# A change to a kernel

A Trainium2 kernel in raw Bass. Each change is traced through the code before it is run; then its result is given, and at the end why.

## The inputs

From the reference program:

~~~python
kernel_name = 'mk_prb_d1_jaxref_r8_a6d265'
~~~

The reference program's inputs, by name, type and shape:

~~~text
L0_attn_x: float32 [16, 256, 128]
L0_attn_Wq: float32 [128, 128]
L0_attn_bq: float32 [128]
L0_attn_Wl: float32 [128, 32]
L0_attn_bl: float32 [32]
L0_attn_Wk: float32 [32, 128]
L0_attn_bk: float32 [128]
L0_attn_Wv: float32 [32, 128]
L0_attn_bv: float32 [128]
L0_attn_Wo: float32 [128, 128]
L0_attn_bo: float32 [128]
L0_ffn_Wq: float32 [128, 256]
L0_ffn_bq: float32 [256]
L0_ffn_bn_gamma: float32 [32]
L0_ffn_bn_beta: float32 [32]
L0_ffn_sub_key0: float32 [32, 16]
L0_ffn_sub_key1: float32 [32, 16]
L0_ffn_expert_down: float32 [128, 128]
L0_ffn_expert_up: float32 [128, 128]
~~~

## The kernel

This version passes the check below. Parts that the changes do not touch are left out, as marked.

~~~python
from contextlib import ExitStack
import numpy as np
import concourse.bass as bass
from concourse import mybir
F32 = mybir.dt.float32
BF16 = mybir.dt.bfloat16
ALU = mybir.AluOpType
ACT = mybir.ActivationFunctionType
AX = mybir.AxisListType.X
P = 128
NEG = -1.0e20
C_ID, C_AVG, C_GRP = 0, 128, 256
# ... lines 13 to 22 left out
def program(nc, x, Wq, bq, Wl, bl, Wk, bk, Wv, bv, Wo, bo,
            fWq, fbq, gamma, beta, key0, key1, down, up, const, scratch, out):
    B, S, D = x.shape
    T = B * S
    NT = T // P
    CH = 512
    NC = T // CH
    TC = CH // P
    BT = S // P
    L = Wl.shape[1]
    H, DH = 16, 8
    NPAIR = H // 2
    SCALE = float(DH) ** -0.5
    VC = DH + 1
    VT = 2 * H * VC
    FH, FQ = 8, 32
    G = 2 * FH
    NK = 32
    TOP = 4
    KP = NK + TOP
    E = down.shape[0]
    TERMS = 6
    ROWS = TERMS * DH
# ... lines 46 to 48 left out
    RING = 4
    LAG = 11
# ... lines 51 to 54 left out
    with ctx:
# ... lines 56 to 60 left out
        ident = cst[:, C_ID:C_ID + P]
        ident_b = ident.bitcast(BF16).rearrange("p (n a) -> p n a", a=2)[:, :, 1]
# ... lines 63 to 66 left out
        wo_sb = sb("wo_sb", [P, D])
# ... lines 68 to 70 left out
        vecs = sb("vecs", [P, 10])
# ... lines 72 to 75 left out
        kblk = sb("kblk", [P, 8, NK])
        x_sb = sb("x_sb", [P, NT, D])
        xnT = sb("xnT", [P, T])
        gT = xnT
        st6 = sb("st6", [P, NT, 6]); mv = sb("mv", [P, NT, 2])
        ve = sb("ve", [P, NT]); sd = sb("sd", [P, NT]); rs = sb('rs', [P, NT])
        nm = ve
        eps = sb("eps", [P, 1])
        vhat = sb("vhat", [P, VC + NT * VT])
# ... lines 85 to 87 left out
        fqT = sb("fqT", [P, 2, T])
        rn_t = sb("rn_t", [P, CH]); rn = sb("rn", [P, NT, G])
        QS = sb("QS", [P, RING, NPAIR, S], BF16)
        KS = sb("KS", [P, RING, NPAIR, S], BF16)
        negm = sb("negm", [P, 2, BT, 2, NPAIR])
        mpart = sb("mpart", [P, BT, 2, 2, NPAIR], BF16)
        mT = sb("mT", [2 * H, S], BF16)
        Eb = sb("Eb", [P, 4, 2 * BT * S])
        xn_sb = Eb[:, 0, :].rearrange("p (a t d) -> p a t d", a=2, t=TC)
        sq = [Eb[:, 1 - i, :].rearrange("p (r n) -> p r n", r=2) for i in range(2)]
        q32 = Eb[:, 2, :].rearrange("p (r n) -> p r n", r=2)
        r32 = Eb[:, 3, :].rearrange("p (r n) -> p r n", r=2)
        Osb = sb("Osb", [P, 2, S])
        rden = sb("rden", [P, BT * H]); on = sb("on", [P, BT, D]); onT = sb("onT", [P, S])
        ysb = sb("ysb", [P, 2, BT, D])
        NH = BT * FH
        s_sb = sb("s_sb", [P, NH, 2, KP]); r_sb = sb("r_sb", [P, NH, KP])
        top8 = sb("top8", [P, NH, 2, 8]); top4 = sb("top4", [P, NH, 8])
        ZW = NK + 3 * TOP
        z_sb = sb("z_sb", [P, NH, ZW])
        den = sb("den", [P, NH, 2]); dinv = sb("dinv", [P, NH, 2])
        cmp = sb("cmp", [P, NH, TOP, TOP]); cm2 = sb("cm2", [P, NH, TOP, 2])
        ties = sb("ties", [P, NH, 6]); rank = sb("rank", [P, 4, NH, TOP])
        p0 = sb("p0", [P, NH, TOP]); p0s = sb("p0s", [P, NH, 2]); p0r = sb("p0r", [P, 3, NH])
# ... lines 112 to 117 stand in the diff
        psO, psM = bank[0][:, :], bank[1][:, :]
        psX = [psO, SI[1][:, 512:1024]]
        psQ, psK, psV = SJ[:, 0:512], SJ[:, 512:1024], SI[1][:, 0:512]
        psW = psQ
# ... lines 122 to 130 stand in the diff
            "ba bb bc bd bn dve_step "
            "ff sq n2 n2c n2r n2s rnT rn g g_ev "
            "si mx mh ms mt mt_ev mrow "
            "sj ex pv o_ev ct rd on onp onT "
            "fs fs_ev t8 t4 mr z ze es fd fe "
            "cmp c2 tie rk sel p0 ps p1 p2 dd fa rest "
            "pr last_pr wt wg y fin st0 st1 xb").split()
        s = {n: sem("s_" + n) for n in names}
        s_x = [sem(f"s_x{c}") for c in range(NC)]
        s_load = [sem(f"s_load{i}") for i in range(RING)]
        VSPLIT = 5
# ... lines 142 to 148 stand in the diff
            return col(v).unsqueeze(0).to_broadcast([4, FQ, 1])
        W0LOADS = [(cst[:, :], const), (wl_sb[:, :], Wl), (wkv_in[:, 0, :], Wk), (wkv_in[:, 1, :], Wv),
                   (vecs[0:L, 6:7], col(bl))]
        WLOADS = [(fwq_sb[:, :], fWq), (wq_sb[:, :], Wq), (vecs[:, 0:1], col(bq)), (vecs[:, 1:2], col(bk)),
                  (vecs[:, 7:8], col(bv)), (vecs[:, 4:5], col(fbq[0:P])), (vecs[:, 5:6], col(fbq[P:2 * P]))]
        W2LOADS = [(vecs[:, 2:3], four(gamma)), (vecs[:, 3:4], four(beta)),
                   (wo_sb[:, :], Wo), (down_sb[:, :], down), (up_sb[:, :], up),
                   (keys[:, 0, :], key0), (keys[:, 1, :], key1),
                   (bo_sb[:, :], bo.rearrange("(a n) -> a n", a=1).to_broadcast([P, D]))]
        NW0, NW, NW2 = (16 * len(w) for w in (W0LOADS, WLOADS, W2LOADS))
        NSPILL = 2 * PARTS
        NLOAD = 2 * sum(len(runs) for runs in RUNS)
        @block.sync
        def _(sp):
            for c in range(NC):
                sp.dma_start(x_sb[:, TC * c:TC * (c + 1), :], xt[:, TC * c:TC * (c + 1), :]).then_inc(s_x[c], 16)
                if c == 0:
                    for dst, src in W0LOADS:
                        sp.dma_start(dst, src).then_inc(s["w0"], 16)
                if c == 1:
                    for dst, src in WLOADS:
                        sp.dma_start(dst, src).then_inc(s["w"], 16)
            for dst, src in W2LOADS:
                sp.dma_start(dst, src).then_inc(s["w2"], 16)
            for e in range(2):
                r0 = 64 * e + ROWS
                ones = KS[r0:r0 + 2, :, :, :].rearrange("p a r n -> p (a r n)").bitcast(F32)
                sp.dma_start(ones.rearrange("p (a n) -> p a n", n=32),
                             const[0:2, C_ONE:C_END].unsqueeze(1).to_broadcast([2, RING * NPAIR * S // 64, 32])).then_inc(s["kone"], 16)
# ... lines 178 to 186 left out
            def load(b, e):
# ... lines 188 to 191 left out
                for t, dst in ((0, QS[:, b % RING]), (1, KS[:, b % RING])):
                    for term, part, length in RUNS[t]:
                        r0 = 64 * e + DH * term
                        src = scratch[t, c, NPAIR * e:NPAIR * (e + 1), part:part + length].rearrange("r a d n -> (a d) r n")
# ... lines 196 to 219 left out
        def _(act):
            A = nc.scalar.activation
            def first_part(c, t):
                nm = "qk"[t]
# ... lines 224 to 227 left out
            def second_part(c, t):
                nm = "qk"[t]
# ... lines 230 to 279 left out
            for slot in range(NSLOT):
                k = slot % 8
                if FILTER <= slot < FILTER + NC:
# ... lines 283 to 288 left out
                    A(sq[c % 2], fqT[:, :, c * CH:(c + 1) * CH], ACT.Square,
                      bias=bnv[:, 8:9], scale=bnv[:, 7:8]).then_inc(s["sq"], 1)
# ... lines 291 to 313 left out
                if k == 7 and 0 <= ba < B:
                    act.wait_ge(s["onp"], ba + 1)
                    if ba >= 1:
                        act.wait_ge(s["y"], ba)
                    A(onT[:, :], psM[:, 0:S], ACT.Identity, bias=vecs[:, 9:10]).then_inc(s["onT"], 1)
                by = (slot - LAG - 13) // 8
                if k == 0 and 0 <= by < B:
                    act.wait_ge(s["y"], by + 1)
                    if by >= 2:
                        act.wait_ge(s[f"st{by % 2}"], 16 * (by // 2))
                    A(ysb[:, by % 2, :, :].rearrange("p t d -> p (t d)"), psM[:, 0:S], ACT.Copy).then_inc(s["fin"], 1)
                n = slot - LAG
                if 0 <= n < NPAIR * B:
                    act.wait_ge(s["sj"], n + 1)
                    if n >= 4:
                        act.wait_ge(s["pv"], (n - 4) // 2 + 1)
                    elif n == 0:
# ... lines 331 to 333 left out
                    A(Eb[:, n % 4, :], SJ[:, :], ACT.Exp).then_inc(s["ex"], 1)
                if k == 0 and 0 <= b < B:
                    act.wait_ge(s["mt"], b + 1)
                    if b >= 1:
                        act.wait_ge(s["mrow"], 32 * b)
                    A(mT[:, :], psM[0:2 * H, 0:S], ACT.Copy).then_inc(s["mt_ev"], 1)
                if k == 6 and slot < NPAIR * B:
                    fb = fqT[:, :, slot // 8 * S:(slot // 8 + 1) * S]
                    A(fb, fb, ACT.Identity, bias=bnv[:, 8:9], scale=bnv[:, 7:8]).then_inc(s["ff"], 1)
                if slot == FILTER + NC:
                    act.wait_ge(s["n2r"], NC // 2)
                    A(rn_t[:, :], rn_t[:, :], ACT.Sqrt).then_inc(s["n2s"], 1)
# ... lines 346 to 351 stand in the diff
            turn = nc.tensor.transpose
            def project_qk(c):
                xc = xnT[:, c * CH:(c + 1) * CH]
                pe.wait_ge(s["xnT"], c + 1)
                if c >= 1:
                    pe.wait_ge(s["q_ev"], c)
                mm(psQ, wq_sb[:, :], xc, start=True, stop=True).then_inc(s["q"], 1)
                if c >= 1:
                    pe.wait_ge(s["k_ev"], c)
                mm(psK, wkv[:, 0, :], xc, start=True, stop=True).then_inc(s["k"], 1)
            def project_f(c):
                for r in range(2):
# ... lines 364 to 366 left out
                    mm(psF[i % 3], fwq_sb[:, r * P:(r + 1) * P], xnT[:, c * CH:(c + 1) * CH],
                       start=True, stop=True).then_inc(s["f"], 1)
            def project_v(c):
                xc = xnT[:, c * CH:(c + 1) * CH]
                if c >= 1:
                    pe.wait_ge(s["v_ev"], c)
                for t in range(TC):
                    last = mm(psV[:, t * P:(t + 1) * P], xc[:, t * P:(t + 1) * P], wkv[:, 1, :], start=True, stop=True)
                last.then_inc(s["v"], 1)
            def turn_x(c):
                pe.wait_ge(s["xn"], c + 1)
                if c >= 2:
                    pe.wait_ge(s["xnT"], c - 1)
                for t in range(TC):
                    last = turn(psX[c % 2][:, t * P:(t + 1) * P], xn_sb[:, c % 2, t, :], ident)
                last.then_inc(s["xT"], 1)
            pe.wait_ge(s["w0"], NW0)
# ... lines 384 to 407 left out
            pe.wait_ge(s["xnT"], NC)
# ... lines 409 to 412 left out
            pe.wait_ge(s["w2"], NW2)
            mm(psX[1][:, 0:E], down_sb[:, :], ident, start=True, stop=True).then_inc(s["dT"], 1)
            def si(n):
                b, pr = n // NPAIR, n % NPAIR
                if pr == 0:
                    pe.wait_ge(s_load[b % RING], 16 * NLOAD * (b // RING + 1))
                if n == 0:
                    pe.wait_ge(s["f_ev"], 2 * NC)
                elif n == 1:
                    pe.wait_ge(s["v_ev"], NC)
                    pe.wait_ge(s["downT"], 1)
                else:
                    pe.wait_ge(s["mx"], n - 1)
                for t in range(BT):
                    for e in range(2):
                        r = slice(64 * e, 64 * e + ROWS)
                        last = mm(SI[n % 2][:, (e * BT + t) * S:(e * BT + t + 1) * S],
                                  QS[r, b % RING, pr, t * P:(t + 1) * P], KS[r, b % RING, pr, :], start=True, stop=True)
                last.then_inc(s["si"], 1)
            def norms(c):
                pe.wait_ge(s["sq"], c + 1)
                if c >= 2 and c % 2 == 0:
                    pe.wait_ge(s["n2c"], c // 2)
                for r in range(2):
                    at = C_GRP + 120 - G * (c % 2) - 8 * r
                    for j in range(TC):
                        last = mm(psN[32 * j:32 * j + 32, (c // 2) * P:(c // 2 + 1) * P], cst[:, at:at + 32],
# ... lines 440 to 445 stand in the diff
                if slot == 0:
                    bn_variance()
                if slot == FILTER + NC + 1:
                    pe.wait_ge(s["n2s"], 1)
                    for t in range(NC // 2):
# ... lines 451 to 492 stand in the diff
                    norms(slot - FILTER)
                c = slot
                if c < NC:
                    if c >= 2:
                        pe.wait_ge(s["g_ev"], c - 1)
                    else:
                        pe.wait_ge(s["q_ev"], NC)
                        pe.wait_ge(s["k_ev"], NC)
                        pe.wait_ge(s["downT"], 1)
                    mm(psG[c % 2], downT[:, :], xnT[:, c * CH:(c + 1) * CH], start=True, stop=True).then_inc(s["g"], 1)
                if slot == 3:
                    pe.wait_ge(s["krep"], 1)
                    mm(psM[:, 0:NK], keys_rep[:, :, :, :].rearrange("k h a d -> k (h a d)"), cst[0:NK, 0:NK],
# ... lines 506 to 572 stand in the diff
            step = [0]
            V.memset(eps[:, :], LN_EPS).then_inc(s["eps"], 1)
            V.memset(vhat[:, VC + VSPLIT * TC * VT:], 0.0).then_inc(s["vzero2"], 1)
            dve.wait_ge(s["vzero2"], 1)
            V.memset(v_tiles(VSPLIT, NC)[:, :, DH:VC], 1.0).then_inc(s["vone"], 1)
            def chain(i):
                step[0] += 1
                i.then_inc(s["dve_step"], 1)
                dve.wait_ge(s["dve_step"], step[0])
            def q_ev(c):
                dve.wait_ge(s["q"], c + 1)
                if c == 0:
                    dve.wait_ge(s["w"], NW)
# ... lines 586 to 588 left out
                V.tensor_scalar(q32[:, 0, :], psQ, vecs[:, 0:1], SCALE, ALU.add, ALU.mult).then_inc(s["q_ev"], 1)
            def k_ev(c):
# ... lines 591 to 594 left out
                V.tensor_scalar(q32[:, 1, :], psK, vecs[:, 8:9], None, ALU.add).then_inc(s["k_ev"], 1)
            def v_rows(c):
                dve.wait_ge(s["v"], c + 1)
                if c == 0:
                    dve.wait_ge(s["vone"], 2)
                V.tensor_copy(v_tiles(c, c + 1)[:, :, 0:DH], psV.rearrange("p (n v) -> p n v", v=DH)).then_inc(s["v_ev"], 1)
# ... lines 601 to 618 left out
                V.tensor_copy(xnT[:, c * CH:(c + 1) * CH], psX[c % 2]).then_inc(s["xnT"], 1)
# ... lines 620 to 679 left out
            for slot in range(NSLOT):
                k = slot % 8
                b = slot // 8 - 1
                if slot < NPAIR * B:
                    bb, pr = slot // NPAIR, slot % NPAIR
# ... lines 685 to 687 left out
                    V.tensor_reduce(negm[:, bb % 2, :, :, pr].rearrange("p t e -> p e t"),
                                    SI[slot % 2][:, :].rearrange("p (e t j) -> p e t j", e=2, j=S),
                                    axis=AX, op=ALU.max, negate=True).then_inc(s["mx"], 1)
# ... lines 691 to 696 left out
                    V.tensor_tensor(wgT[:, :], psM[:, 0:S], gT[:, b * S:(b + 1) * S], ALU.mult).then_inc(s["wg"], 1)
                b = (slot - LAG - 10) // 8
                if k == 5 and 0 <= b < B:
                    dve.wait_ge(s["ct"], b + 1)
                    ct = psM.rearrange("p (c r) -> p c r", r=32)[:, :, 0:2 * VC].rearrange("p c (u v) -> p c u v", u=2)
# ... lines 702 to 715 left out
                if slot == FILTER + NC + 1:
# ... lines 717 to 720 left out
                    last.then_inc(s["rn"], 1)
                if k in (2, 3) and 0 <= b < B:
                    t = k - 2
                    dve.wait_ge(s["fs_ev"], 2 * b + t + 1)
                    if b >= 1:
                        dve.wait_ge(s["sel"], b)
                        dve.wait_ge(s["t4"], 2 * b)
                    for h in range(FH * t, FH * (t + 1)):
                        for a in range(2):
                            last = V.max(top8[:, h, a, :], s_sb[:, h, a, 0:NK])
                    last.then_inc(s["t8"], 1)
                if k == 6 and 0 <= b < B:
                    dve.wait_ge(s["ze"], b + 1)
                    if b >= 1:
                        dve.wait_ge(s["fa"], b)
                        dve.wait_ge(s["rest"], b)
                    V.tensor_reduce(den[:, :, :], z_sb[:, :, NK + TOP:ZW].rearrange("p h (a k) -> p h a k", a=2),
                                    axis=AX, op=ALU.add).then_inc(s["fd"], 1)
                    dve.wait_ge(s["fd"], b + 1)
                    V.reciprocal(dinv[:, :, :], den[:, :, :]).then_inc(s["fe"], 1)
                if k in (4, 5, 6, 7) and 0 <= b < B:
                    quarter = k - 4
                    t = quarter // 2
                    dve.wait_ge(s["t4"], 2 * b + t + 1)
                    if b >= 1:
                        dve.wait_ge(s["pr"], 4 * b - 2 * (1 - t))
                    for h in range(NH // 4 * quarter, NH // 4 * (quarter + 1)):
                        last = V.match_replace(r_sb[:, h, :], top4[:, h, :], s_sb[:, h, 1, :], NEG)
                    last.then_inc(s["mr"], 1)
                b = slot // 8 - 2
                if k == 0 and 0 <= b < B:
                    dve.wait_ge(s["ze"], b + 1)
# ... lines 753 to 769 stand in the diff
            TT = V.tensor_tensor
            V.memset(vhat[:, 0:VC + VSPLIT * TC * VT], 0.0).then_inc(s["vzero"], 1)
            pool.wait_ge(s["vzero"], 1)
            V.memset(v_tiles(0, VSPLIT)[:, :, DH:VC], 1.0).then_inc(s["vone"], 1)
            V.memset(s_sb[:, :, :, NK:KP], NEG)
            V.memset(top4[:, :, TOP:8], NEG).then_inc(s["pad"], 1)
            def residues(c):
                for t, nm in enumerate(("q", "k")):
                    pool.wait_ge(s["hi_" + nm], c + 1)
                    if c >= 1:
                        pool.wait_ge(s["lo_" + nm], c)
                        pool.wait_ge(s["mid_" + nm], c)
                    TT(r32[:, t, :], q32[:, t, :], parts[:, c % 2, t, 0, :], ALU.subtract).then_inc(s["r_" + nm], 1)
                pool.wait_ge(s["mid_q"], c + 1)
                TT(parts[:, c % 2, 0, 2, :], r32[:, 0, :], parts[:, c % 2, 0, 1, :], ALU.subtract).then_inc(s["lo_q"], 1)
                pool.wait_ge(s["mid_k"], c + 1)
                TT(parts[:, c % 2, 1, 2, :], r32[:, 1, :], parts[:, c % 2, 1, 1, :], ALU.subtract).then_inc(s["lo_k"], 1)
            for c in range(NC):
                residues(c)
                if c == 2:
                    pool.wait_ge(s["w2"], NW2)
                    TT(keys_sq[:, :, :], keys[:, :, :], keys[:, :, :], ALU.mult).then_inc(s["kn1"], 1)
# ... lines 792 to 794 left out
                if c == 6:
                    pool.wait_ge(s["kn5"], 1)
                    for h in range(4):
                        last = TT(keys_rep[:, h, :, :], keys[:, :, :],
                                  keys_n[:, :, 0:1].to_broadcast([NK, 2, 16]), ALU.mult)
                    last.then_inc(s["krep"], 1)
            for slot in range(NSLOT):
# ... lines 802 to 809 left out
                if k in (2, 3) and 0 <= b < B:
                    t = k - 2
                    hs = slice(FH * t, FH * (t + 1))
# ... lines 813 to 815 left out
                    V.tensor_copy(top4[:, hs, 0:TOP], top8[:, hs, 1, 0:TOP]).then_inc(s["t4"], 1)
                if k == 3 and 0 <= b < B:
# ... lines 818 to 824 left out
                    rb = rn[:, BT * b:BT * (b + 1), :].rearrange("p t (h a) -> p (t h) a", a=2)
# ... lines 826 to 831 left out
                    first = s_sb[:, :, 0, 0:TOP]
                    best = top8[:, :, 0, 0:TOP]
# ... lines 834 to 839 left out
                    V.tensor_scalar(cmp[:, :, :, :], cmp[:, :, :, :], 0.0, None, ALU.is_gt).then_inc(s["cmp"], 1)
                    pool.wait_ge(s["tie"], 2 * b + 1)
                    V.tensor_scalar(ties[:, :, :], ties[:, :, :], 0.0, None, ALU.is_equal).then_inc(s["tie"], 1)
# ... lines 843 to 845 left out
                    TT(rank[:, 0, :, :], cm2[:, :, :, 0], cm2[:, :, :, 1], ALU.add).then_inc(s["rk"], 1)
                    pool.wait_ge(s["tie"], 2 * b + 2)
                    for i, (lo, n, at) in enumerate(((1, 3, 0), (2, 2, 3), (3, 1, 5))):
                        pool.wait_ge(s["rk"], 4 * b + i + 1)
                        TT(rank[:, 0, :, lo:TOP], rank[:, 0, :, lo:TOP], ties[:, :, at:at + n], ALU.add).then_inc(s["rk"], 1)
                    pool.wait_ge(s["rk"], 4 * b + 4)
                    V.tensor_scalar(rank[:, 1, :, :], rank[:, 0, :, :], float(TOP), None, ALU.is_lt).then_inc(s["sel"], 1)
                if k == 6 and 0 <= b < B:
                    pool.wait_ge(s["ze"], b + 1)
                    pool.wait_ge(s["sel"], b + 1)
                    TT(p0[:, :, :], rank[:, 1, :, :], z_sb[:, :, NK:NK + TOP], ALU.mult).then_inc(s["p0"], 1)
                    pool.wait_ge(s["p0"], b + 1)
                    TT(p0s[:, :, :], p0[:, :, 0:2], p0[:, :, 2:4], ALU.add).then_inc(s["ps"], 1)
                    pool.wait_ge(s["ps"], b + 1)
                    TT(p0r[:, 0, :], p0s[:, :, 0], p0s[:, :, 1], ALU.add).then_inc(s["p1"], 1)
                    pool.wait_ge(s["fe"], b + 1)
                    TT(dd[:, :], dinv[:, :, 0], dinv[:, :, 1], ALU.mult).then_inc(s["dd"], 1)
                    pool.wait_ge(s["p1"], b + 1)
                    TT(p0r[:, 1, :], den[:, :, 0], p0r[:, 0, :], ALU.subtract).then_inc(s["p2"], 1)
                    pool.wait_ge(s["dd"], b + 1)
                    TT(a0[:, :, :], p0[:, :, :], dd[:, :].unsqueeze(2).to_broadcast([P, NH, TOP]), ALU.mult)\
                        .then_inc(s["fa"], 1)
                    pool.wait_ge(s["p2"], b + 1)
                    TT(p0r[:, 2, :], p0r[:, 1, :], dinv[:, :, 0], ALU.mult).then_inc(s["rest"], 1)
                bm = slot // 8
                if k == 7 and bm < B:
                    pool.wait_ge(s["mx"], NPAIR * (bm + 1))
                    if bm >= 1:
                        pool.wait_ge(s["mt"], bm)
                    most = negm[:, bm % 2, :, :, :]
                    V.tensor_copy(mpart[:, :, :, 0, :], most).then_inc(s["mh"], 1)
# ... lines 877 to 883 stand in the diff
                    if b >= 1:
                        pool.wait_ge(s["wt"], 2 * b - 1 + t)
                    hs = slice(FH * t, FH * (t + 1))
                    TT(prod[:, t, :, :, :], r_sb[:, hs, 0:NK].unsqueeze(2).to_broadcast([P, FH, TOP, NK]),
                       a0[:, hs, :].unsqueeze(3).to_broadcast([P, FH, TOP, NK]), ALU.mult).then_inc(s["pr"], 1)
                    pool.wait_ge(s["pr"], 4 * b + 2 * t + 1)
# ... lines 890 to 895 stand in the diff
BY_HEAD = ("L0_attn_Wq", "L0_attn_bq", "L0_attn_Wk", "L0_attn_bk")
def head_order(a):
    return a.reshape(-1, 2, 2, 2, 2, 8).transpose(0, 3, 1, 4, 2, 5).reshape(a.shape)
def kernel(**inputs):
    import concourse.bacc as bacc
    from concourse.bass_utils import run_bass_kernel_spmd
    nc = bacc.Bacc("TRN2", target_bir_lowering=False, num_devices=1)
    arrays, args = {}, []
    for name in NAMES:
        a = np.asarray(inputs[name])
        a = np.ascontiguousarray(head_order(a) if name in BY_HEAD else a)
        arrays[name] = a
# ... lines 908 to 915 left out
~~~

## The check

Each version is built for the chip and then run in the instruction-level simulator with its race detector on. The run must end, and the outputs must be finite and agree with the reference within bounds. A version can fail by a data race, a semaphore race, a deadlock, NaN or inf, wrong values, a read of memory that it has not written, or a refusal by the build. The simulator fills memory that was never written with NaN and refuses most reads of bytes that still belong to an earlier tile.

## Change 1, to the kernel above

~~~diff
--- before.py
+++ after.py
@@ -112,6 +112,8 @@
         dd = sb("dd", [P, NH]); a0 = sb("a0", [P, NH, TOP])
         prod = sb("prod", [P, BT, FH, TOP, NK])
         wgT = sb("wgT", [P, S])
+        s_last = fqT[:, 0, 0:NH * 2 * KP].rearrange("p (h a k) -> p h a k", a=2, k=KP)
+        wgT_last = fqT[:, 1, 0:S]
         SI = [ctx.enter_context(nc.psum_tensor(f"SI{i}", [P, 1024], F32)) for i in range(2)]
         SJ = ctx.enter_context(nc.psum_tensor("SJ", [P, 1024], F32))
         bank = [ctx.enter_context(nc.psum_tensor(f"bank{i}", [P, 512], F32)) for i in range(2)]
@@ -122,9 +124,12 @@
         psF = [SI[0][:, 0:512], SI[0][:, 512:1024], psM]
         psN = psO
         psG = [SJ[:, 0:512], SJ[:, 512:1024]]
+        psS = [SI[0][:, 0:512], SI[0][:, 512:1024]]
+        psT, psC, psP = SI[0][:, 0:S], SI[1][:, 0:512], SI[0][:, 512:512 + S]
+        psY = SJ[:, :].rearrange("p (t z) -> p t z", t=2)[:, :, 0:D]
         FILTER = 2
         names = (
-            "w0 w w2 eps stats aggr std rstd nm xn xT xnT vzero vzero2 vone kone pad "
+            "w0 w w2 eps stats aggr std rstd nm xn xT xnT vzero vzero2 vone kone pad pad2 "
             "wl wl_ev wkv wkv_ev q q_ev k k_ev v v_ev f f_ev f_st "
             "hi_q hi_k r_q r_k mid_q mid_k lo_q lo_k spill0 spill1 "
             "kn1 kn2 kn3 kn4 kn5 krep kmm kblk dT downT "
@@ -142,7 +147,11 @@
         def v_tiles(c0, c1):
             return vhat[:, VC + c0 * TC * VT:VC + c1 * TC * VT].rearrange("p (n v) -> p n v", v=2 * VC)
         block = ctx.enter_context(nc.Block())
-        NSLOT = NPAIR * B + LAG + 6
+        NSLOT = NPAIR * B
+        N0 = NSLOT - LAG
+        LB = B - 1
+        def second(n):
+            return SJ if n <= N0 else (SJ, SI[1], SI[0])[(n - N0) % 3]
         def col(v):
             return v.rearrange("(p a) -> p a", a=1)
         def four(v):
@@ -346,6 +355,53 @@
                 if k == 5 and 0 <= b < B:
                     act.wait_ge(s["z"], b + 1)
                     A(z_sb[:, :, :], z_sb[:, :, :], ACT.Exp).then_inc(s["ze"], 1)
+            def weights(n):
+                act.wait_ge(s["sj"], n + 1)
+                act.wait_ge(s["pv"], (n - 4) // 2 + 1)
+                A(Eb[:, n % 4, :], second(n)[:, :], ACT.Exp).then_inc(s["ex"], 1)
+            def last_scores(t):
+                act.wait_ge(s["fs"], 2 * LB + t + 1)
+                A(s_last[:, FH * t:FH * (t + 1), :, 0:NK].rearrange("p h a k -> p (h a) k"),
+                  psS[t].rearrange("p (g k) -> p g k", k=NK), ACT.Copy).then_inc(s["fs_ev"], 1)
+            def outputs(q):
+                act.wait_ge(s["pv"], 2 * q + 2)
+                act.wait_ge(s["ct"], q // 2)
+                A(Osb[:, q % 2, :], psO[:, (q % 2) * S:(q % 2 + 1) * S], ACT.Copy).then_inc(s["o_ev"], 1)
+            def heads_turned(b, src):
+                act.wait_ge(s["onp"], b + 1)
+                act.wait_ge(s["y"], b)
+                A(onT[:, :], src, ACT.Identity, bias=vecs[:, 9:10]).then_inc(s["onT"], 1)
+            def finished(b, src):
+                act.wait_ge(s["y"], b + 1)
+                act.wait_ge(s[f"st{b % 2}"], 16 * (b // 2))
+                A(ysb[:, b % 2, :, :], src, ACT.Copy).then_inc(s["fin"], 1)
+            in_bank = psM[:, 0:S].rearrange("p (t d) -> p t d", d=D)
+            finished(LB - 2, in_bank)
+            act.wait_ge(s["pad2"], 1)
+            last_scores(0)
+            weights(N0)
+            act.wait_ge(s["mt"], B)
+            act.wait_ge(s["mrow"], 32 * LB)
+            A(mT[:, :], psM[0:2 * H, 0:S], ACT.Copy).then_inc(s["mt_ev"], 1)
+            last_scores(1)
+            weights(N0 + 1)
+            outputs(2 * LB - 2)
+            for n in range(N0 + 2, N0 + 5):
+                weights(n)
+            outputs(2 * LB - 1)
+            weights(N0 + 5)
+            act.wait_ge(s["z"], B)
+            A(z_sb[:, :, :], z_sb[:, :, :], ACT.Exp).then_inc(s["ze"], 1)
+            for n in range(N0 + 6, N0 + 9):
+                weights(n)
+            outputs(2 * LB)
+            weights(N0 + 9)
+            heads_turned(LB - 1, psM[:, 0:S])
+            weights(N0 + 10)
+            finished(LB - 1, in_bank)
+            outputs(2 * LB + 1)
+            heads_turned(LB, psP)
+            finished(LB, psY)
         @block.tensor
         def _(pe):
             mm = nc.tensor.matmul
@@ -440,6 +496,84 @@
                                   sq[c % 2][:, r, j * P:(j + 1) * P], start=(c % 2 + r == 0), stop=(c % 2 + r == 2),
                                   tile_position=(0, 32 * j), skip_group_check=True)
                 last.then_inc(s["n2"], 1)
+            def sj(n):
+                b, pr = n // NPAIR, n % NPAIR
+                if pr == 0:
+                    pe.wait_ge(s["mrow"], 32 * (b + 1))
+                if n == 0:
+                    pe.wait_ge(s["kone"], 32)
+                    pe.wait_ge(s["g_ev"], NC)
+                elif n <= N0:
+                    pe.wait_ge(s["ex"], n)
+                elif n == N0 + 1:
+                    pe.wait_ge(s["mx"], NSLOT)
+                elif n == N0 + 2:
+                    pe.wait_ge(s["fs_ev"], 2 * B)
+                else:
+                    pe.wait_ge(s["ex"], n - 2)
+                for t in range(BT):
+                    for e in range(2):
+                        r = slice(64 * e, 64 * e + ROWS + 2)
+                        last = mm(second(n)[:, (e * BT + t) * S:(e * BT + t + 1) * S],
+                                  KS[r, b % RING, pr, t * P:(t + 1) * P],
+                                  QS[r, b % RING, pr, :], start=True, stop=True)
+                last.then_inc(s["sj"], 1)
+            def values(g):
+                b = g // 4
+                pe.wait_ge(s["ex"], 2 * g + 2)
+                q, u = g // 2, g % 2
+                if g == 0:
+                    pe.wait_ge(s["rn"], 1)
+                    pe.wait_ge(s["v_ev"], NC)
+                elif q >= 2 and u == 0:
+                    pe.wait_ge(s["o_ev"], q if 2 * g >= N0 - 1 else q - 1)
+                for t in range(BT):
+                    for c in range(4):
+                        h = 8 * (q % 2) + 2 * c + u
+                        v0 = VC + (BT * b + t) * VT + 2 * VC * h - VC * u
+                        e0 = ((c % 2) * BT + t) * S
+                        last = mm(psO[32 * c:32 * c + 2 * VC, (q % 2) * S:(q % 2 + 1) * S], vhat[:, v0:v0 + 2 * VC],
+                                  Eb[:, (2 * g + c // 2) % 4, e0:e0 + S], start=(u + t == 0), stop=(u + t == BT),
+                                  tile_position=(0, 32 * c), skip_group_check=True)
+                last.then_inc(s["pv"], 1)
+            def turn_maxima(b):
+                pe.wait_ge(s["ms"], b + 1)
+                if b >= 2:
+                    pe.wait_ge(s["fin"], b - 1)
+                for t in range(BT):
+                    last = mm(psM[0:2 * H, t * P:(t + 1) * P], mpart[:, t, :, :, :].rearrange("p e a r -> p (e a r)"),
+                              ident_b, start=True, stop=True)
+                last.then_inc(s["mt"], 1)
+            def scores(b, t, dst):
+                tok = (BT * b + t) * P
+                for r in range(2):
+                    last = mm(dst[:, 256 * r:256 * (r + 1)], fqT[:, r, tok:tok + P],
+                              kblk[:, :, :].rearrange("p g k -> p (g k)"), start=True, stop=True)
+                last.then_inc(s["fs"], 1)
+            def turn_products(t, dst):
+                for h in range(FH):
+                    last = mm(dst[:, t * P:(t + 1) * P], prod[:, t, h, :, :].rearrange("p i j -> p (i j)"), ident,
+                              start=(h == 0), stop=(h == FH - 1), is_transpose=True)
+                last.then_inc(s["wt"], 1)
+            def turn_outputs(b, dst):
+                pe.wait_ge(s["o_ev"], 2 * (b + 1))
+                pe.wait_ge(s["wg"], b + 1)
+                for t in range(BT):
+                    for q in range(2):
+                        last = turn(dst[:, (2 * t + q) * P:(2 * t + q + 1) * P], Osb[:, q, t * P:(t + 1) * P], ident)
+                last.then_inc(s["ct"], 1)
+            def turn_heads(b, dst):
+                pe.wait_ge(s["on"], b + 1)
+                for t in range(BT):
+                    last = turn(dst[:, t * P:(t + 1) * P], on[:, t, :], ident)
+                last.then_inc(s["onp"], 1)
+            def finish(b):
+                pe.wait_ge(s["onT"], b + 1)
+                for t in range(BT):
+                    mm(psM[:, t * D:(t + 1) * D], onT[:, t * P:(t + 1) * P], wo_sb[:, :], start=True, stop=False)
+                    mm(psM[:, t * D:(t + 1) * D], wgT[:, t * P:(t + 1) * P], up_sb[:, :], start=False, stop=False)
+                    last = mm(psM[:, t * D:(t + 1) * D], ident, x_sb[:, BT * b + t, :], start=False, stop=True)
+                last.then_inc(s["y"], 1)
             si(0)
             for slot in range(NSLOT):
                 k = slot % 8
@@ -451,42 +585,11 @@
                         last = turn(psN[:, t * P:(t + 1) * P], rn_t[:, t * P:(t + 1) * P], ident)
                     last.then_inc(s["rnT"], 1)
                 n = slot - LAG
-                if 0 <= n < NPAIR * B:
-                    b, pr = n // NPAIR, n % NPAIR
-                    if pr == 0:
-                        pe.wait_ge(s["mrow"], 32 * (b + 1))
-                    if n >= 1:
-                        pe.wait_ge(s["ex"], n)
-                    else:
-                        pe.wait_ge(s["kone"], 32)
-                        pe.wait_ge(s["g_ev"], NC)
-                    for t in range(BT):
-                        for e in range(2):
-                            r = slice(64 * e, 64 * e + ROWS + 2)
-                            last = mm(SJ[:, (e * BT + t) * S:(e * BT + t + 1) * S],
-                                      KS[r, b % RING, pr, t * P:(t + 1) * P],
-                                      QS[r, b % RING, pr, :], start=True, stop=True)
-                    last.then_inc(s["sj"], 1)
+                if n >= 0:
+                    sj(n)
                 m = slot - LAG - 3
-                if m >= 0 and m % 2 == 0 and m // 2 < 4 * B:
-                    g = m // 2
-                    b = g // 4
-                    pe.wait_ge(s["ex"], 2 * g + 2)
-                    q, u = g // 2, g % 2
-                    if g == 0:
-                        pe.wait_ge(s["rn"], 1)
-                        pe.wait_ge(s["v_ev"], NC)
-                    elif q >= 2 and u == 0:
-                        pe.wait_ge(s["o_ev"], q - 1)
-                    for t in range(BT):
-                        for c in range(4):
-                            h = 8 * (q % 2) + 2 * c + u
-                            v0 = VC + (BT * b + t) * VT + 2 * VC * h - VC * u
-                            e0 = ((c % 2) * BT + t) * S
-                            last = mm(psO[32 * c:32 * c + 2 * VC, (q % 2) * S:(q % 2 + 1) * S], vhat[:, v0:v0 + 2 * VC],
-                                      Eb[:, (2 * g + c // 2) % 4, e0:e0 + S], start=(u + t == 0), stop=(u + t == BT),
-                                      tile_position=(0, 32 * c), skip_group_check=True)
-                    last.then_inc(s["pv"], 1)
+                if m >= 0 and m % 2 == 0:
+                    values(m // 2)
                 if slot < NPAIR * B - 1:
                     si(slot + 1)
                 if FILTER <= slot < FILTER + NC:
@@ -506,67 +609,79 @@
                        start=True, stop=True).then_inc(s["kmm"], 1)
                 b = slot // 8 - 1
                 if k == 0 and 0 <= b < B:
-                    pe.wait_ge(s["ms"], b + 1)
-                    if b >= 2:
-                        pe.wait_ge(s["fin"], b - 1)
-                    for t in range(BT):
-                        last = mm(psM[0:2 * H, t * P:(t + 1) * P], mpart[:, t, :, :, :].rearrange("p e a r -> p (e a r)"),
-                                  ident_b, start=True, stop=True)
-                    last.then_inc(s["mt"], 1)
+                    turn_maxima(b)
                 if k in (1, 2) and 0 <= b < B:
-                    t = k - 1
-                    if b == 0 and t == 0:
+                    if b == 0 and k == 1:
                         pe.wait_ge(s["kblk"], 1)
-                    if t == 0:
+                    if k == 1:
                         pe.wait_ge(s["mt_ev"], b + 1)
                         pe.wait_ge(s["ff"], b + 1)
                     else:
                         pe.wait_ge(s["fs_ev"], 2 * b + 1)
-                    tok = (BT * b + t) * P
-                    for r in range(2):
-                        last = mm(psM[:, 256 * r:256 * (r + 1)], fqT[:, r, tok:tok + P],
-                                  kblk[:, :, :].rearrange("p g k -> p (g k)"), start=True, stop=True)
-                    last.then_inc(s["fs"], 1)
+                    scores(b, k - 1, psM)
                 b = (slot - LAG - 8) // 8
                 if k in (3, 4) and 0 <= b < B:
                     t = k - 3
-                    if b < B - 1 or t == 0:
-                        pe.wait_ge(s["pr"], 4 * b + 2 * t + 2)
-                    else:
-                        pe.wait_ge(s["last_pr"], 2)
+                    pe.wait_ge(s["pr"], 4 * b + 2 * t + 2)
                     if t == 0:
-                        if b + 1 < B:
-                            pe.wait_ge(s["fs_ev"], 2 * (b + 2))
-                        else:
-                            pe.wait_ge(s["fin"], b)
-                    for h in range(FH):
-                        last = mm(psM[:, t * P:(t + 1) * P], prod[:, t, h, :, :].rearrange("p i j -> p (i j)"), ident,
-                                  start=(h == 0), stop=(h == FH - 1), is_transpose=True)
-                    last.then_inc(s["wt"], 1)
+                        pe.wait_ge(s["fs_ev"], 2 * (b + 2))
+                    turn_products(t, psM)
                 b = (slot - LAG - 10) // 8
                 if k == 5 and 0 <= b < B:
-                    pe.wait_ge(s["o_ev"], 2 * (b + 1))
-                    pe.wait_ge(s["wg"], b + 1)
-                    for t in range(BT):
-                        for q in range(2):
-                            last = turn(psM[:, (2 * t + q) * P:(2 * t + q + 1) * P], Osb[:, q, t * P:(t + 1) * P], ident)
-                    last.then_inc(s["ct"], 1)
+                    turn_outputs(b, psM)
                 b = (slot - LAG - 11) // 8
                 if k == 6 and 0 <= b < B:
-                    pe.wait_ge(s["on"], b + 1)
-                    for t in range(BT):
-                        last = turn(psM[:, t * P:(t + 1) * P], on[:, t, :], ident)
-                    last.then_inc(s["onp"], 1)
+                    turn_heads(b, psM)
                 b = (slot - LAG - 12) // 8
                 if k == 7 and 0 <= b < B:
-                    pe.wait_ge(s["onT"], b + 1)
                     if b == 0:
                         pe.wait_ge(s["xb"], 4)
-                    for t in range(BT):
-                        mm(psM[:, t * D:(t + 1) * D], onT[:, t * P:(t + 1) * P], wo_sb[:, :], start=True, stop=False)
-                        mm(psM[:, t * D:(t + 1) * D], wgT[:, t * P:(t + 1) * P], up_sb[:, :], start=False, stop=False)
-                        last = mm(psM[:, t * D:(t + 1) * D], ident, x_sb[:, BT * b + t, :], start=False, stop=True)
-                    last.then_inc(s["y"], 1)
+                    finish(b)
+            pe.wait_ge(s["mx"], NSLOT - 1)
+            pe.wait_ge(s["ff"], B)
+            for t in range(BT):
+                scores(LB, t, psS[t])
+            sj(N0)
+            turn_maxima(LB)
+            values(4 * LB - 3)
+            sj(N0 + 1)
+            sj(N0 + 2)
+            values(4 * LB - 2)
+            pe.wait_ge(s["mt_ev"], B)
+            pe.wait_ge(s["pr"], 4 * LB - 2)
+            turn_products(0, psM)
+            sj(N0 + 3)
+            sj(N0 + 4)
+            sj(N0 + 5)
+            values(4 * LB - 1)
+            pe.wait_ge(s["pr"], 4 * LB)
+            turn_products(1, psM)
+            sj(N0 + 6)
+            turn_outputs(LB - 1, psM)
+            values(4 * LB)
+            sj(N0 + 7)
+            sj(N0 + 8)
+            values(4 * LB + 1)
+            sj(N0 + 9)
+            turn_heads(LB - 1, psM)
+            sj(N0 + 10)
+            values(4 * LB + 2)
+            finish(LB - 1)
+            pe.wait_ge(s["ex"], N0 + 9)
+            pe.wait_ge(s["last_pr"], 2)
+            turn_products(0, psT)
+            values(4 * LB + 3)
+            pe.wait_ge(s["last_pr"], 4)
+            turn_products(1, psT)
+            turn_outputs(LB, psC)
+            for t in range(BT):
+                mm(psY[:, t, :], wgT_last[:, t * P:(t + 1) * P], up_sb[:, :], start=True, stop=False)
+                mm(psY[:, t, :], ident, x_sb[:, BT * LB + t, :], start=False, stop=False)
+            turn_heads(LB, psP)
+            pe.wait_ge(s["onT"], B)
+            for t in range(BT):
+                last = mm(psY[:, t, :], onT[:, t * P:(t + 1) * P], wo_sb[:, :], start=False, stop=True)
+            last.then_inc(s["y"], 1)
         @block.vector
         def _(dve):
             V = nc.vector
@@ -753,17 +868,83 @@
                     dve.wait_ge(s["mr"], 4 * b + 4)
                     V.scalar_tensor_tensor(r_sb[:, :, 0:NK], r_sb[:, :, 0:NK], NEG, z_sb[:, :, 0:NK],
                                            ALU.is_equal, ALU.mult).then_inc(s["es"], 1)
-                if k == 1 and b == B - 1:
-                    dve.wait_ge(s["fa"], B)
-                    dve.wait_ge(s["es"], B)
-                    dve.wait_ge(s["wt"], 2 * b)
-                    V.tensor_tensor(prod[:, 1, :, :, :], r_sb[:, FH:NH, 0:NK].unsqueeze(2).to_broadcast([P, FH, TOP, NK]),
-                                    a0[:, FH:NH, :].unsqueeze(3).to_broadcast([P, FH, TOP, NK]), ALU.mult)\
-                        .then_inc(s["last_pr"], 1)
-                    dve.wait_ge(s["last_pr"], 1)
-                    dve.wait_ge(s["rest"], B)
-                    lastx = prod[:, 1, :, TOP - 1, NK - 1]
-                    V.tensor_tensor(lastx, lastx, p0r[:, 2, FH:NH], ALU.add).then_inc(s["last_pr"], 1)
+            def gated(b, src, dst):
+                dve.wait_ge(s["wt"], 2 * (b + 1))
+                V.tensor_tensor(dst[:, :], src, gT[:, b * S:(b + 1) * S], ALU.mult).then_inc(s["wg"], 1)
+            def normalised(b, src):
+                dve.wait_ge(s["ct"], b + 1)
+                ct = src.rearrange("p (c r) -> p c r", r=32)[:, :, 0:2 * VC].rearrange("p c (u v) -> p c u v", u=2)
+                dve.wait_ge(s["onp"], b)
+                V.reciprocal(rden[:, :].rearrange("p (c u) -> p c u", u=2), ct[:, :, :, DH]).then_inc(s["rd"], 1)
+                dve.wait_ge(s["rd"], b + 1)
+                V.tensor_tensor(on[:, :, :].rearrange("p t (c u v) -> p (t c) u v", u=2, v=DH), ct[:, :, :, 0:DH],
+                                rden[:, :].rearrange("p (c u) -> p c u", u=2).unsqueeze(3).to_broadcast([P, BT * H // 2, 2, DH]),
+                                ALU.mult).then_inc(s["on"], 1)
+            def second_half(b):
+                dve.wait_ge(s["ze"], b + 1)
+                dve.wait_ge(s["mr"], 4 * b + 4)
+                V.scalar_tensor_tensor(r_sb[:, :, 0:NK], r_sb[:, :, 0:NK], NEG, z_sb[:, :, 0:NK],
+                                       ALU.is_equal, ALU.mult).then_inc(s["es"], 1)
+            second_half(LB - 1)
+            dve.wait_ge(s["sel"], LB)
+            dve.wait_ge(s["t4"], 2 * LB)
+            for t in range(2):
+                dve.wait_ge(s["fs_ev"], 2 * LB + t + 1)
+                for h in range(FH * t, FH * (t + 1)):
+                    for a in range(2):
+                        last = V.max(top8[:, h, a, :], s_last[:, h, a, 0:NK])
+                last.then_inc(s["t8"], 1)
+            for t in range(2):
+                dve.wait_ge(s["t4"], 2 * LB + t + 1)
+                dve.wait_ge(s["pr"], 4 * LB - 2 * (1 - t))
+                for h in range(FH * t, FH * (t + 1)):
+                    last = V.match_replace(r_sb[:, h, :], top4[:, h, :], s_last[:, h, 1, :], NEG)
+                last.then_inc(s["mr"], 2)
+            dve.wait_ge(s["y"], LB - 1)
+            gated(LB - 1, psM[:, 0:S], wgT)
+            first = s_last[:, :, 0, 0:TOP]
+            best = top8[:, :, 0, 0:TOP]
+            dve.wait_ge(s["t8"], 2 * B)
+            V.tensor_tensor(cmp[:, :, :, :], best.unsqueeze(2).to_broadcast([P, NH, TOP, TOP]),
+                            first.unsqueeze(3).to_broadcast([P, NH, TOP, TOP]), ALU.subtract).then_inc(s["cmp"], 1)
+            V.tensor_tensor(ties[:, :, 0:3], first[:, :, 1:4], first[:, :, 0:3], ALU.subtract)
+            V.tensor_tensor(ties[:, :, 3:5], first[:, :, 2:4], first[:, :, 0:2], ALU.subtract)
+            V.tensor_tensor(ties[:, :, 5:6], first[:, :, 3:4], first[:, :, 0:1], ALU.subtract).then_inc(s["tie"], 1)
+            dve.wait_ge(s["cmp"], 2 * LB + 1)
+            V.tensor_scalar(cmp[:, :, :, :], cmp[:, :, :, :], 0.0, None, ALU.is_gt).then_inc(s["cmp"], 1)
+            dve.wait_ge(s["tie"], 2 * LB + 1)
+            V.tensor_scalar(ties[:, :, :], ties[:, :, :], 0.0, None, ALU.is_equal).then_inc(s["tie"], 1)
+            dve.wait_ge(s["cmp"], 2 * LB + 2)
+            V.tensor_tensor(cm2[:, :, :, :], cmp[:, :, :, 0:2], cmp[:, :, :, 2:4], ALU.add).then_inc(s["c2"], 1)
+            dve.wait_ge(s["c2"], LB + 1)
+            V.tensor_tensor(rank[:, 0, :, :], cm2[:, :, :, 0], cm2[:, :, :, 1], ALU.add).then_inc(s["rk"], 1)
+            dve.wait_ge(s["tie"], 2 * LB + 2)
+            for i, (lo, n, at) in enumerate(((1, 3, 0), (2, 2, 3), (3, 1, 5))):
+                dve.wait_ge(s["rk"], 4 * LB + i + 1)
+                V.tensor_tensor(rank[:, 0, :, lo:TOP], rank[:, 0, :, lo:TOP], ties[:, :, at:at + n], ALU.add).then_inc(s["rk"], 1)
+            dve.wait_ge(s["rk"], 4 * LB + 4)
+            V.tensor_scalar(rank[:, 1, :, :], rank[:, 0, :, :], float(TOP), None, ALU.is_lt).then_inc(s["sel"], 1)
+            second_half(LB)
+            dve.wait_ge(s["fa"], LB)
+            dve.wait_ge(s["rest"], LB)
+            V.tensor_reduce(den[:, :, :], z_sb[:, :, NK + TOP:ZW].rearrange("p h (a k) -> p h a k", a=2),
+                            axis=AX, op=ALU.add).then_inc(s["fd"], 1)
+            dve.wait_ge(s["fd"], B)
+            V.reciprocal(dinv[:, :, :], den[:, :, :]).then_inc(s["fe"], 1)
+            normalised(LB - 1, psM)
+            dve.wait_ge(s["fa"], B)
+            dve.wait_ge(s["es"], B)
+            dve.wait_ge(s["wt"], 2 * LB)
+            for t in range(2):
+                hs = slice(FH * t, FH * (t + 1))
+                V.tensor_tensor(prod[:, t, :, :, :], r_sb[:, hs, 0:NK].unsqueeze(2).to_broadcast([P, FH, TOP, NK]),
+                                a0[:, hs, :].unsqueeze(3).to_broadcast([P, FH, TOP, NK]), ALU.mult).then_inc(s["last_pr"], 1)
+                dve.wait_ge(s["last_pr"], 2 * t + 1)
+                dve.wait_ge(s["rest"], B)
+                lastx = prod[:, t, :, TOP - 1, NK - 1]
+                V.tensor_tensor(lastx, lastx, p0r[:, 2, hs], ALU.add).then_inc(s["last_pr"], 1)
+            gated(LB, psT, wgT_last)
+            normalised(LB, psC)
         @block.gpsimd
         def _(pool):
             V = nc.gpsimd
@@ -877,7 +1058,7 @@
                     pool.wait_ge(s["mh"], bm + 1)
                     TT(mpart[:, :, :, 1, :], most, mpart[:, :, :, 0, :], ALU.subtract).then_inc(s["ms"], 1)
                 b = slot // 8 - 2
-                if k in (0, 1) and 0 <= b < B and not (b == B - 1 and k == 1):
+                if k in (0, 1) and 0 <= b < B:
                     t = k
                     pool.wait_ge(s["fa"], b + 1)
                     pool.wait_ge(s["es"], b + 1)
@@ -890,6 +1071,50 @@
                     pool.wait_ge(s["rest"], b + 1)
                     lastx = prod[:, t, :, TOP - 1, NK - 1]
                     TT(lastx, lastx, p0r[:, 2, hs], ALU.add).then_inc(s["pr"], 1)
+                if slot == 68:
+                    pool.wait_ge(s["fs"], 10)
+                    V.memset(s_last[:, :, :, NK:KP], NEG).then_inc(s["pad2"], 1)
+            b = LB
+            for t in range(2):
+                hs = slice(FH * t, FH * (t + 1))
+                if t == 0:
+                    pool.wait_ge(s["fa"], b)
+                    pool.wait_ge(s["es"], b)
+                pool.wait_ge(s["wt"], 2 * b - 3 + t)
+                TT(prod[:, t, :, :, :], r_sb[:, hs, 0:NK].unsqueeze(2).to_broadcast([P, FH, TOP, NK]),
+                   a0[:, hs, :].unsqueeze(3).to_broadcast([P, FH, TOP, NK]), ALU.mult).then_inc(s["pr"], 1)
+                pool.wait_ge(s["pr"], 4 * b - 3 + 2 * t)
+                pool.wait_ge(s["rest"], b)
+                lastx = prod[:, t, :, TOP - 1, NK - 1]
+                TT(lastx, lastx, p0r[:, 2, hs], ALU.add).then_inc(s["pr"], 1)
+                pool.wait_ge(s["t8"], 2 * b + t + 1)
+                pool.wait_ge(s["mr"], 4 * b)
+                V.tensor_copy(top4[:, hs, 0:TOP], top8[:, hs, 1, 0:TOP]).then_inc(s["t4"], 1)
+            pool.wait_ge(s["fs_ev"], 2 * b + 2)
+            pool.wait_ge(s["fd"], b)
+            pool.wait_ge(s["p0"], b)
+            rb = rn[:, BT * b:BT * (b + 1), :].rearrange("p t (h a) -> p (t h) a", a=2)
+            def each(a, n):
+                return rb[:, :, a:a + 1].to_broadcast([P, NH, n])
+            TT(z_sb[:, :, NK:NK + TOP], s_last[:, :, 0, 0:TOP], each(0, TOP), ALU.mult)
+            TT(z_sb[:, :, NK + TOP:NK + 2 * TOP], top8[:, :, 0, 0:TOP], each(0, TOP), ALU.mult)
+            TT(z_sb[:, :, NK + 2 * TOP:ZW], top8[:, :, 1, 0:TOP], each(1, TOP), ALU.mult)
+            TT(z_sb[:, :, 0:NK], s_last[:, :, 1, 0:NK], each(1, NK), ALU.mult).then_inc(s["z"], 1)
+            pool.wait_ge(s["ze"], b + 1)
+            pool.wait_ge(s["sel"], b + 1)
+            TT(p0[:, :, :], rank[:, 1, :, :], z_sb[:, :, NK:NK + TOP], ALU.mult).then_inc(s["p0"], 1)
+            pool.wait_ge(s["p0"], b + 1)
+            TT(p0s[:, :, :], p0[:, :, 0:2], p0[:, :, 2:4], ALU.add).then_inc(s["ps"], 1)
+            pool.wait_ge(s["ps"], b + 1)
+            TT(p0r[:, 0, :], p0s[:, :, 0], p0s[:, :, 1], ALU.add).then_inc(s["p1"], 1)
+            pool.wait_ge(s["fe"], b + 1)
+            TT(dd[:, :], dinv[:, :, 0], dinv[:, :, 1], ALU.mult).then_inc(s["dd"], 1)
+            pool.wait_ge(s["p1"], b + 1)
+            TT(p0r[:, 1, :], den[:, :, 0], p0r[:, 0, :], ALU.subtract).then_inc(s["p2"], 1)
+            pool.wait_ge(s["dd"], b + 1)
+            TT(a0[:, :, :], p0[:, :, :], dd[:, :].unsqueeze(2).to_broadcast([P, NH, TOP]), ALU.mult).then_inc(s["fa"], 1)
+            pool.wait_ge(s["p2"], b + 1)
+            TT(p0r[:, 2, :], p0r[:, 1, :], dinv[:, :, 0], ALU.mult).then_inc(s["rest"], 1)
 NAMES = ["L0_attn_x", "L0_attn_Wq", "L0_attn_bq", "L0_attn_Wl", "L0_attn_bl", "L0_attn_Wk", "L0_attn_bk",
          "L0_attn_Wv", "L0_attn_bv", "L0_attn_Wo", "L0_attn_bo", "L0_ffn_Wq", "L0_ffn_bq", "L0_ffn_bn_gamma",
          "L0_ffn_bn_beta", "L0_ffn_sub_key0", "L0_ffn_sub_key1", "L0_ffn_expert_down", "L0_ffn_expert_up"]
~~~

### Trace

1. The hunks, in order.
 - Allocation: `s_last` and `wgT_last` become views of `fqT`.
 - Views `psS`, `psT`, `psC`, `psP` (in SI), `psY` (in SJ); new semaphore `pad2`.
 - `NSLOT` shrinks to `NPAIR * B`; `N0`, `LB` and `second(n)` (SJ, SI[1], SI[0] rotation) appear.
 - ScalarE: an unrolled tail with scores, exps, outputs and final copies.
 - TensorE: loop bodies become functions; a tail follows, and the last-batch special case leaves the loop.
 - VectorE: `last_pr` leaves the loop; the tail does batches LB-1 and LB.
 - GpSimd: a pad memset at slot 68, and a tail for products of LB-1 and softmax work of LB.

2. Constants. psM holds 512 columns and `ct` uses 2·BT·P of it, so S=256, BT=2, D=128. `slot == 68` exists, and `VSPLIT` 5 with `c == 6` suits NC=8, T=4096, B=16. This fits every printed count. Then NSLOT=128, N0=117, LB=15, NH=16, KP=36.

3. Does each loop stop exactly where its tail begins?
 - TensorE, slot 127: `sj` reaches n=116; `values` has m=112 at slot 126, so g=56; maxima and scores reach b=14 (slots 120-122); products, outputs, heads and `finish` reach b=13.
 - The tail starts at sj(117), values(57), turn_maxima(15), products of 14 and finish(14).
 - VectorE's second half reaches b=13, top-8 and `mr` b=14. GpSimd's products reach b=13 (slot 121).
 - ScalarE's `by` reaches 12, and `finished(LB - 2)` is 13.
 - The ScalarE lines issuing `o_ev` and `fs_ev` in the loop are left out. No gap or repeat appears in the printed indices.

4. Is `fqT` dead where it is reused? `s_last` takes 16·2·36=1152 columns of row 0, tokens of batches 0 to 4. The memset waits `fs` ≥ 10, which is scores through b=4. Each of those followed a wait on `ff`, so the in-place affine is finished too. `last_scores` waits `fs` ≥ 31 and `pad2` ≥ 1. Batch 15's scores read tokens from 3840. `wgT_last` covers only batch 0 in row 1, and VectorE has passed `fs_ev` ≥ 32 before writing it. The pad columns reach `match_replace` through `pad2`, then `fs_ev`. Every read byte has a writer, so no NaN comes from here.

5. SI reuse. Scores of batch 15 enter SI[0] after `mx` ≥ 127, which covers si(126); si(127) is in SI[1]. sj(117) uses SJ after `ex` ≥ 117. sj(118) uses SI[1] after `mx` ≥ 128. sj(119) uses SI[0] after `fs_ev` ≥ 32. From n=120 the bank pair was last used by n-3, and `ex` ≥ n-2 means exp n-3 is done: n=120 needs 118, n=127 needs 125. sj(120) also waits `mrow` 512, following the mT copy, which no later TensorE work gates. The rotation is ordered.

6. psO and Eb. values(58), q=29, has 116 ≥ N0-1 and waits `o_ev` ≥ 29, so outputs(28) has left the bank. values(60) waits 30 and values(62) waits 31. The Trainium skill makes two engines in one bank and quadrant a collision even on disjoint columns; these waits separate them. For Eb, weights(118) waits `pv` ≥ 58, whose group 57 read exps 114 and 115; weights(127) waits 62, group 61 reading 122 and 123. Osb: outputs(28) waits `ct` ≥ 14, outputs(30) waits 15.

7. psM in the tail. turn_maxima(15) waits `fin` ≥ 14, which is finished(13). Products of 14 wait `mt_ev` 16 and `pr` 58, then 60. gated(14) waits `wt` 30; turn_outputs(14) waits `wg` 15; normalised(14) waits `ct` 15; turn_heads(14) waits `on` 15; finish(14) waits `onT` 15; finished(14) waits `y` 15. Each handover has a wait each way.

8. Could these waits form a circle? VectorE's top-8 for batch 15 needs `fs_ev` 31, from ScalarE after finished(13), and 32, after weights(117) and the mT copy too. GpSimd alternates: product t=0 (`pr` 58), top4 t=0 (`t8` 31), product t=1 (`pr` 60), top4 t=1 (`t8` 32). VectorE issues both max groups before waiting `t4` 31, so neither starves. ScalarE's `z` ≥ 16 stands after weights(122). By then TensorE may run through sj(125), which needs only `ex` 123. GpSimd's z needs `fd` 15, `p0` 15, `fs_ev` 32, all available. `ze` 16 then frees second_half(15), normalised(14) and turn_heads(14). heads_turned(14) precedes weights(127), while sj(127) needs only `ex` 125. No cycle.

9. GpSimd and VectorE scratch. Product waits with b=15 standing for batch 14: `wt` 27+t and `pr` 57+2t, the loop's formulas at 14. match_replace writes r_sb half 0 after `pr` ≥ 58 and half 1 after 60, so GpSimd has read them. `mr` rises by 2 twice to 64, as second_half(15) demands. top8 is rewritten after `sel` 15 and `t4` 30; the batch-14 z read is covered by `ze` 15. rank[:,1] was read by p0 of batch 14; VectorE passed `t4` 32, issued behind GpSimd's `fa` 15. den and dinv wait `fa` 15 and `rest` 15.

10. The chain moved to VectorE: `cmp` waits 31 and 32, `rk` 61 through 64, `tie` 31 and 32, `c2` 16. Could GpSimd's earlier increments be outstanding? `sel` ≥ 15 comes after them through its own chain, so counts start settled. The three `ties` writes share one increment; ScalarE and VectorE queues are strict FIFO per the Trainium skill, but completion is not spelled out there. Disjoint writes precede the one that increments, and the following `dve.wait_ge(s["tie"], 2 * LB + 1)` waits on the last. Same-engine results elsewhere here carry a wait.

11. Final batch. Products into psT wait `ex` ≥ 126, and exp 125 was SI[0]'s last reader; `last_pr` 2 and 4 cover prod. psC waits through `ex` 128 in values(63), the last SI[1] reader. psP is SI[0]'s second bank, while gated(15) reads the first. psY places t=0 and t=1 in separate SJ banks, so one `start=True` cannot clear the other's bits; the Trainium skill limits clearing to one bank. turn_heads(15) between writes another bank. `wgT_last` is read after `wg` 16; onT is rewritten after `y` 15. finished(15) waits `y` 16 and `st1` 112, seven earlier odd stores.

12. Legality: GpSimd touches only SBUF; ScalarE and VectorE outputs are SBUF; each matmul stays within one bank. `(h a)` merges at stride 36 since h strides 72. Nothing new is allocated.

13. Forecast: no fault is established. The riskiest new access is the reuse of SI[0] for scores, weights and products, closed by `pe.wait_ge(s["mx"], NSLOT - 1)`, `fs_ev` 2·B and `ex` N0+9. Residual risk lies in unprinted loop lines. A pass is expected.

Verdict before the run: it passes the check (chance of passing: 80 in 100).

### Result

The version passed the check. It also gave the right result on a Trainium2 chip.

## Why change 1 passed

A near version failed with a data race:

~~~text
PsumBankConflict: PSUM bank conflict (core 0): PE WRITE(bank0) and the earlier Activation READ(bank0) both use PSUM bank 6, partitions 0-31, and nothing orders them: the earlier instruction is Activation instruction #367 and engine PE is only synchronized with Activation instructions through #365.
Prior Instruction I-1487 : ACT Activation wait:S[s_ct]>=14 out=[dt.float32@Osb_set:[[512, 128], [1, 256]]] in=[dt.float32@bank0_set:[[512, 128], [1, 256]], 0, 1, 0] func=ActivationFunctionType.Copy  update:S[s_o_ev]++1
[cut]
~~~

From that version to this one:

~~~diff
--- before.py
+++ after.py
@@ -527,5 +527,5 @@
                     pe.wait_ge(s["v_ev"], NC)
                 elif q >= 2 and u == 0:
-                    pe.wait_ge(s["o_ev"], q if 2 * g + 1 > N0 else q - 1)
+                    pe.wait_ge(s["o_ev"], q if 2 * g >= N0 - 1 else q - 1)
                 for t in range(BT):
                     for c in range(4):
~~~

The easiest place to break is `bank0` (PSUM bank 6 in the message) early in the TensorE tail, in the last groups of batch 14. `values(58)` has q=29, u=0 and writes columns 256 to 511 of `psO`. `outputs(28)` reads columns 0 to 255 of that bank. The columns are disjoint, but the Trainium skill's PSUM page makes any two engines in one bank and quadrant collide, and the message enforces that.

The near version asked `2 * g + 1 > N0`. With g=58 and N0=117 that is 117 > 117, false, so TensorE waited `o_ev` ≥ 28, which covers ScalarE only through `outputs(27)`. The message names a ScalarE copy with `s_ct` ≥ 14, incrementing `s_o_ev`. Both `outputs(28)` and `outputs(29)` match that, but `values(60)` waited `o_ev` ≥ 30 in the near version too, which leaves `outputs(2 * LB - 2)`.

No other wait covered it. `ex` ≥ 118 reaches `weights(117)`, `sj(119)` waits `fs_ev` ≥ 32, and ScalarE then issues `weights(118)` and `outputs(28)`. Likely #365 is `last_scores(1)`, and #367 is two instructions later.

The new test, `2 * g >= N0 - 1`, is 116 >= 116, true, so the wait becomes `o_ev` ≥ 29 and `outputs(28)` has finished. It cannot circle: `outputs(28)` needs `pv` 58, from `values(57)`, already issued.

In the kernel before the change the same `q - 1` wait followed `sj(2g+3)`, whose `ex` wait on `n` likely gave the missing order; the loop's copy is not printed. In the tail, `sj(118)` and `sj(119)` wait on `mx` and `fs_ev` instead.

The trace in hindsight. The forecast was right. Step 6 decided it: it took `values(58)` with 116 ≥ N0-1, got `o_ev` ≥ 29 and cited the bank-and-quadrant rule. Recounted, one sentence is false as written: step 12's "Nothing new is allocated" holds for SBUF and PSUM, but `pad2` is a new semaphore, as step 1 lists. Step 13 named the SI[0] reuse as riskiest, but the near run failed at `bank0`. Step 2's B=16 was inferred by fit; the message's `s_ct` ≥ 14 confirms it, since `outputs(2 * LB - 2)` waits `ct` ≥ LB-1. Step 3 left the loop copies of `o_ev` and `fs_ev` open, and step 10 the `ties` writes that share one increment; the passed check settles both for the checker, and the right result on a chip shows no harm there. No second fault was named.

To carry over. When a steady loop is unrolled into a tail that moves scores to other banks, recheck each same-bank PSUM handover at the first tail trip: work the guard's boundary with real numbers, and list which other waits used to order it.
